# A change to a kernel

A Trainium2 kernel in raw Bass. Each change is traced through the code before it is run; then its result is given, and at the end why.

## The inputs

From the reference program:

~~~python
kernel_name = 'mk_recurrent_d2_jaxref_r8_273d60'
~~~

The reference program's inputs, by name, type and shape:

~~~text
L0_attn_x: float32 [2, 1024, 128]
L0_attn_w_qkv: float32 [128, 3072]
L0_attn_b_qkv: float32 [3072]
L0_attn_w_out: float32 [1024, 128]
L0_attn_b_out: float32 [128]
L0_ffn_router_w: float32 [128, 16]
L0_ffn_router_bias: float32 [16]
L0_ffn_expert_gate_w: float32 [15, 128, 64]
L0_ffn_expert_up_w: float32 [15, 128, 64]
L0_ffn_expert_down_w: float32 [15, 64, 128]
L0_ffn_conv_w: float32 [64, 128, 3]
L0_ffn_shared_up_w: float32 [128, 64]
L0_ffn_shared_down_w: float32 [64, 128]
L1_attn_gamma: float32 [128]
L1_attn_w_qkv: float32 [128, 3072]
L1_attn_w_out: float32 [1024, 128]
L1_ffn_w1_w: float32 [512, 128]
L1_ffn_w1_s: float32 [512]
L1_ffn_w2_w: float32 [512, 128]
L1_ffn_w2_s: float32 [512]
L1_ffn_h1_w: float32 [512, 512]
L1_ffn_h1_s: float32 [512]
L1_ffn_h2_w: float32 [512, 512]
L1_ffn_h2_s: float32 [512]
L1_ffn_w3_w: float32 [128, 512]
L1_ffn_w3_s: float32 [128]
~~~

## The kernel

This version passes the check below. Parts that the changes do not touch are left out, as marked.

~~~python
import math
from contextlib import ExitStack
import concourse.bass as bass
from concourse import mybir
F32 = mybir.dt.float32
F32R = mybir.dt.float32r
ACT = mybir.ActivationFunctionType
ALU = mybir.AluOpType
AX_X = mybir.AxisListType.X
P = 128
SEQS, LEN = 2, 1024
TOKENS = SEQS * LEN
CH = 512
CHUNKS = TOKENS // CH
HALVES = LEN // CH
HEADS, HD = 16, 64
PAIRS = HEADS // 2
STEPS = SEQS * PAIRS
KT = LEN // P
TT = CH // P
EXPERTS = 16
# ... lines 22 to 26 left out
HEAD_W = {"wo": (PAIRS, P), "bq": (2, PAIRS), "bk": (HEADS,), "bv": (HEADS,), "pos": (LEN,), "mask_h": (P,)}
# ... lines 28 to 33 left out
LO = 32
KB = 1024
W_QK = 2 * P
W_V = W_QK + P
class Place:
    def __init__(self, nc, ctx, tag=""):
        self.nc, self.ctx, self.tag = nc, ctx, tag
    def sb(self, name, shape, dt=F32):
        return self.ctx.enter_context(self.nc.sbuf_tensor(self.tag + name, shape, dt))
    def ps(self, name, shape):
        return self.ctx.enter_context(self.nc.psum_tensor(self.tag + name, shape, F32))
    def sem(self, name):
        return self.ctx.enter_context(self.nc.semaphore(self.tag + name))
# ... lines 47 to 49 left out
class Region:
    def __init__(self, nc, start, tag=""):
        self.nc, self.at, self.tag = nc, -(-start // 32) * 32, tag
    def sb(self, name, shape, dt=F32):
        t = self.nc.alloc_sbuf_tensor_at(self.tag + name, shape, dt, offset=self.at)
        self.at += -(-4 * math.prod(shape[1:]) // 32) * 32
        return t
class Const:
    pass
def tile(t):
    return slice(t * P, t * P + P)
def load_head(act, a, w, s_mask, s_bias):
    act.dma_start(w.mask_h[:, :], a["mask"].rearrange("(t h) n -> h t n", h=HEADS)).then_inc(s_mask, 16)
    for s in range(SEQS):
        rows = slice(HD * s, HD * s + HD)
        act.dma_start(w.bk[rows, :], a["bkv0"][0:HD, :]).then_inc(s_bias, 16)
        act.dma_start(w.pos[rows, :], a["pos"][0:HD, :]).then_inc(s_bias, 16)
    for s in range(SEQS):
        rows = slice(HD * s, HD * s + HD)
        for odd in range(2):
            of = slice(HD * odd, HD * odd + HD)
            act.dma_start(w.bq[rows, odd, :], a["bq0"][of, :]).then_inc(s_bias, 16)
BIASES = 4 * SEQS + SEQS
def first_norm(nc, c, a, x, xn, eps, weights_t, moe_raw, moe_w, sel_raw, sel, w, room, at, bank,
# ... lines 74 to 94 left out
    centred, squares = ([room.sb(f"{n}{i}", [P, CH]) for i in range(2)] for n in ("cen", "sq"))
    norm, inverse = (room.sb(n, [P, 2, TT]) for n in ("norm", "inv"))
    s_x = [at.sem(f"s_x{i}") for i in range(CHUNKS)]
    s_ident, s_cols, s_wq, s_wkv, s_wo, s_mask, s_bias, s_l, s_raw = (
        at.sem(n) for n in ("s_ident", "s_cols", "s_wq", "s_wkv", "s_wo0", "s_mask0", "s_bias", "s_l", "s_raw"))
    s_fill, s_mean, s_cen, s_sq, s_var, s_sd, s_rs, s_spread, s_cur = (
        at.sem(n + "0") for n in ("s_fill", "s_mean", "s_cen", "s_sq", "s_var", "s_sd", "s_rs", "s_spread", "s_cur"))
    s_logits, s_lg, s_whi, s_parts, s_route, s_rex, s_turn, s_wt, s_pad = (
        at.sem(n) for n in ("s_logits", "s_lg", "s_whi0", "s_parts", "s_route", "s_rex", "s_turn", "s_wt", "s_pad"))
# ... lines 104 to 106 left out
    PARTS = len(SPLIT)
    ROUTE = {n: i + 1 for i, n in enumerate(("sh0", "sh", "sm", "rsm", "pr", "m8", "m8b", "rep", "two", "two_eps",
                                             "rtwo", "mask", "wt", "cw", "hi", "lo"))}
    MEAN, VAR, SPREAD, LOGITS, TURNED = {0: 2, 1: 3}, 2, {3: 2, 4: 3}, 5, {10: 0, 11: 1, 12: 2, 13: 3}
    def part(t, i):
        size = t.shape[1] // PARTS
        return t[:, i * size:(i + 1) * size]
# ... lines 114 to 117 left out
    def sync(sp):
        for i in ORDER[0:2]:
            sp.dma_start(x[:, i, :], a["x"][:, i * CH:i * CH + CH]).then_inc(s_x[i], 16)
# ... lines 121 to 125 left out
        for i in ORDER[2:]:
            sp.dma_start(x[:, i, :], a["x"][:, i * CH:i * CH + CH]).then_inc(s_x[i], 16)
# ... lines 128 to 156 left out
    def tensor(pe, i):
# ... lines 158 to 170 left out
        elif i in SPREAD:
# ... lines 172 to 181 left out
        else:
            pe.wait_ge(s_route, ROUTE["lo"])
# ... lines 184 to 192 left out
        elif i in SPREAD:
# ... lines 194 to 196 left out
        elif i in TURNED:
# ... lines 198 to 210 left out
    def scalar(act, i):
        if i in MEAN:
            scalar_square(act, MEAN[i])
        elif i == VAR:
            act.wait_ge(s_var, CHUNKS)
            act.activation(norm[:, :, :].rearrange("r p t -> r (p t)"), bank[0][:, 0:2 * TT], ACT.Sqrt, bias=eps[:, :])\
               .then_inc(s_sd, 1)
        elif i == LOGITS + 1:
            act.wait_ge(s_route, ROUTE["sh"])
            act.activation(ex[:, :, :], ex[:, :, :], ACT.Exp).then_inc(s_rex, 1)
        elif i in TURNED:
            k = TURNED[i]
            act.wait_ge(s_turn, k + 1)
            act.activation(weights_t[:, k, :], bank[0], ACT.Copy).then_inc(s_wt, 1)
    def vector_centre(dve, p):
# ... lines 226 to 228 left out
        dve.tensor_tensor(centred[p % 2][:, :], x[:, ORDER[p], :], bank[p if p < 2 else 0], ALU.subtract).then_inc(s_cen, 1)
# ... lines 230 to 247 left out
        elif i in SPREAD:
# ... lines 249 to 254 left out
    def vector(dve, i):
        if i == LOGITS + 1:
# ... lines 257 to 259 left out
            dve.tensor_tensor(ex[:, :, :], lg[:, :, :], wide(top), ALU.subtract).then_inc(s_route, 1)
# ... lines 261 to 290 left out
        elif i == LOGITS + 5:
# ... lines 292 to 296 left out
            dve.wait_ge(s_route, ROUTE["hi"])
            dve.tensor_tensor(cm[:, :, LO:LO + EXPERTS].bitcast(F32R), cw[:, :, :], cm[:, :, E], ALU.subtract)\
# ... lines 299 to 309 left out
    def gpsimd(pool, i):
        if i == 0:
            pool.wait_ge(s_cur, 2)
            pool.tensor_copy(xn[:, 1:CHUNKS:HALVES, 0:HALO], xn[:, 0:CHUNKS:HALVES, CH:CH + HALO])
        if i not in SPLIT:
            return
        j = SPLIT.index(i)
        if j == 0:
            pool.wait_ge(s_raw, 16 * (len(moe_raw) + 1))
        pool.tensor_copy(part(sel, j), part(sel_raw, j))
        for n, (hi, _) in moe_w.items():
            d = pool.tensor_copy(part(hi, j), part(moe_raw[n], j))
        d.then_inc(s_whi, 1)
        pool.wait_ge(s_whi, j + 1)
        for n, (hi, lo) in moe_w.items():
            d = pool.tensor_tensor(part(lo, j), part(moe_raw[n], j), part(hi, j).bitcast(F32), ALU.subtract)
# ... lines 326 to 333 left out
def head_attention(nc, c, xn, w, f, room, at, banks, s_oc):
    s = Const()
    BLK = 128
    BLOCKS = LEN // BLK
    GROUPS, G = 8, 8
    TURN = GROUPS * G
    TURNS = LEN // TURN
    UNIT = 4
    QU = HEADS // UNIT
    UNITS = 3 * QU
    s.TURNS = TURNS
# ... lines 345 to 362 left out
    s_same = at.sem("s_same")
    s_pj, s_qk, s_vo, s_kb = (at.sem(n) for n in ("s_pj", "s_qk", "s_vo", "s_kb"))
    s_score, s_mul, s_red, s_vt, s_vtc, s_wide, s_o = (
        at.sem(n) for n in ("s_score", "s_mul", "s_red", "s_vt", "s_vtc", "s_wide", "s_o"))
    s_top, s_sub, s_ex, s_sum, s_rec, s_prob, s_pt, s_ptc, s_y, s_yc = (
        at.sem(n) for n in ("s_top", "s_sub", "s_ex", "s_sum", "s_rec", "s_prob", "s_pt", "s_ptc", "s_y", "s_yc"))
    def rows(seq):
        return slice(HD * seq, HD * seq + HD)
# ... lines 371 to 374 left out
    FIRST, EACH = 2 * QU, UNITS // 2
    def units(i, of):
        all_units = [divmod(FIRST + i * EACH + u, UNITS) for u in of]
        return [(b, u) for b, u in all_units if b < BLOCKS]
    def tensor_project(pe, b, u):
# ... lines 380 to 392 left out
        for j in range(UNIT):
# ... lines 394 to 400 left out
            for seq in range(SEQS):
                at_token = HALO + b % TT * BLK
                mm = pe.matmul(pj_ps[n % 2][rows(seq), j, :], lhs,
                               xn[:, seq * HALVES + b // TT, at_token:at_token + BLK],
                               start=True, stop=True, skip_group_check=True)
        mm.then_inc(s_pj, 1)
    def tensor_scores(pe, i, half):
# ... lines 408 to 415 left out
        for g in range(GROUPS // 2):
            of = i % 2 * GROUPS + half * GROUPS // 2 + g
            for seq in range(SEQS):
                mm = pe.matmul(s_ps[half][:, seq, tile(g)], q[i // 2 % 2][rows(seq), of, :, :],
                               k[i // 2 % 2][rows(seq), :, of * G:of * G + G], start=True, stop=True)
# ... lines 421 to 429 left out
    def tensor_turn(pe, n):
        pe.wait_ge(s_prob, n + 1)
        pe.wait_ge(s_mul, 2 * min(n + 2, TURNS))
        if n == TURNS - 1:
            pe.wait_ge(s_ptc, n)
        for seq in range(SEQS):
            mm = pe.transpose(p_ps[:, tile(seq)], prob[n % 2][:, seq, :, :], c.ident[:, :])
        mm.then_inc(s_pt, 1)
    def tensor_out(pe, n, r, part):
        if part == 0:
# ... lines 440 to 447 left out
        for t in (2 * part, 2 * part + 1):
            for seq in range(SEQS):
                for odd in range(2):
                    mm = pe.matmul(o_ps[r][rows(odd), t, seq, :], vt[n % 2][:, r * G // 2 + t, rows(seq)],
                                   wide[r][:, seq, t, PAIRS * odd:PAIRS * odd + PAIRS, :],
                                   start=True, stop=True, skip_group_check=True)
        if part:
# ... lines 455 to 462 left out
    def tensor_begin(pe):
        for u in range(FIRST):
# ... lines 465 to 519 left out
    def vector_begin(dve):
        dve.wait_ge(f.s_bias, 16 * BIASES)
        for u in range(FIRST):
# ... lines 523 to 547 left out
    def vector_last(dve):
        n = TURNS - 1
        dve.wait_ge(s_top, n + 1)
        dve.tensor_tensor(ex[n % 2][:, :, :, :], sc[n % 2][:, :, :, :], over_heads(top[n % 2]), ALU.subtract)\
# ... lines 552 to 572 left out
    def scalar_out(act, n, r):
# ... lines 574 to 576 left out
        act.activation(o[:, r * G // 2:r * G // 2 + G // 2, :, :, :].rearrange("r t s p g -> r (t s p g)"),
                       o_ps[r][:, :, :, :].rearrange("r t s n -> r (t s n)"), ACT.Copy).then_inc(s_oc, 1)
    def scalar_values(act, i, half):
# ... lines 580 to 582 left out
        act.activation(vt[i % 2][:, half * G // 2:half * G // 2 + G // 2, :].rearrange("r t n -> r (t n)"), x_ps[half],
                       ACT.Copy).then_inc(s_vtc, 1)
# ... lines 585 to 587 left out
    def scalar_turned(act, n):
        if n >= 1:
            act.wait_ge(s_wide, 2 * n)
        act.wait_ge(s_pt, n + 1)
        act.activation(pt[:, :, :, :].rearrange("r s h t -> r (s h t)"), p_ps, ACT.Copy).then_inc(s_ptc, 1)
    def scalar_y(act, n):
        act.wait_ge(s_y, n + 1)
        tokens = c.y[:, :].rearrange("r (s b o g t) -> r s b o g t", s=SEQS, t=G, g=GROUPS, o=BLK // TURN)
        act.activation(tokens[:, :, n // 2, n % 2, :, :].rearrange("r s g t -> r t s g"),
                       y_ps.rearrange("r s n -> r (s n)").rearrange("r (t s g) -> r t s g", s=SEQS, t=G),
                       ACT.Copy).then_inc(s_yc, 1)
    def scalar(act, i):
        if i == 0:
            act.wait_ge(f.s_bias, 16 * BIASES)
        if i >= 1:
            scalar_exp(act, i - 1)
        for b, u in units(i, (0, 1, 2, 3)):
            scalar_project(act, b, u)
        if i >= 2:
            scalar_out(act, i - 2, 0)
        for b, u in units(i, (4, 5)):
            scalar_project(act, b, u)
        if i >= 2:
            scalar_out(act, i - 2, 1)
        scalar_values(act, i, 0)
        scalar_values(act, i, 1)
        if i >= 1:
            scalar_turned(act, i - 1)
        if i >= 2:
            scalar_y(act, i - 2)
        f.scalar(act, i)
# ... lines 619 to 639 left out
    def gpsimd(pool, i):
        n = i - 1
        if 0 <= n:
            pool.wait_ge(s_top, n + 1)
            pool.tensor_tensor(ex[n % 2][:, :, :, :], sc[n % 2][:, :, :, :], over_heads(top[n % 2]), ALU.subtract)\
# ... lines 645 to 666 left out
def experts(nc, c, f, head, x, xn, xr, xr_hi, xr_lo, eps, weights_t, moe_w, sel, at, only, keep):
    s = Const()
    banks = at.banks(*((n, [P, CH]) for n in ("g_ps0", "u_ps0", "g_ps1", "u_ps1", "w_ps0", "w_ps1", "y_ps", "n_ps")))
    g_ps, u_ps, w_ps = ([banks[i][:, :] for i in of] for of in ((0, 2), (1, 3), (4, 5)))
    y_ps, n_ps = (t[:, :] for t in banks[6:])
    x_hi, x_lo = ([only.sb(f"xm_{part}{i}", [P, HALO + CH], F32R) for i in range(2)] for part in ("hi", "lo"))
    sg, su = ([only.sb(f"{n}{i}", [P, CH]) for i in range(2)] for n in ("sg", "su"))
    RING = 4
    h = [only.sb(f"h{i}", [P, CH]) for i in range(RING)]
    h_hi, h_lo = ([only.sb(f"h{i}{part}", [P, CH], F32R) for i in range(RING)] for part in ("hi", "lo"))
    gcol = keep.sb("gcol", [P, 1])
    own, gate, res, new = (keep.sb(n, [P, CH]) for n in ("own", "gate", "res", "new"))
    centred, squares, rsquares = (keep.sb(n, [P, CH]) for n in ("n1cen", "n1sq", "r1sq"))
    norm, inverse, rnorm, rclip, rinverse = (keep.sb(n, [P, TT]) for n in ("n1norm", "n1inv", "r1norm", "r1clip", "r1inv"))
    s_g, s_u, s_w, s_sg, s_su, s_h, s_hhi, s_hlo, s_y = (
        at.sem(n) for n in ("s_g", "s_u", "s_w", "s_sg", "s_su", "s_h", "s_hhi", "s_hlo", "s_y"))
    s_xhi, s_xlo, s_w8, s_own, s_sum, s_gate, s_gated, s_new = (
        at.sem(n) for n in ("s_xhi", "s_xlo", "s_w8", "s_own", "s_sum", "s_gate", "s_gated", "s_new"))
    s_mean, s_cen, s_sq, s_var, s_sd, s_rs, s_spread, s_xn = (
        at.sem(n) for n in ("s_mean", "s_cen", "s_sq", "s_var", "s_sd", "s_rs", "s_spread", "s_xn"))
    s_rsq, s_rvar, s_rsd, s_rclip, s_rrs, s_rspread, s_xr, s_xrhi, s_xrlo = (
        at.sem(n) for n in ("s_rsq", "s_rvar", "s_rsd", "s_rclip", "s_rrs", "s_rspread", "s_xr", "s_xrhi", "s_xrlo"))
    s_gcol = at.sem("s_gcol")
# ... lines 690 to 699 left out
    now = slice(HALO, HALO + CH)
    def tensor_norm(pe, kn, name):
        if name == "mean":
            if kn == 0:
                pe.wait_ge(head.s_yc, head.TURNS)
# ... lines 705 to 730 left out
    def scalar_norm(act, kn, name):
# ... lines 732 to 746 left out
        elif name == "xr_hi":
            act.wait_ge(s_xr, kn + 1)
            act.activation(xr_hi[:, kn, :], xr[:, kn, :], ACT.Copy).then_inc(s_xrhi, 1)
    def vector_norm(dve, kn, name):
# ... lines 751 to 754 left out
        elif name == "gated":
            dve.wait_ge(s_gate, kn + 1)
            dve.scalar_tensor_tensor(out=new[:, :], in0=c.y[:, kn * CH:kn * CH + CH], scalar=c.cols[:, 0:1],
# ... lines 758 to 761 left out
        elif name == "cen":
            dve.wait_ge(s_mean, kn + 1)
            dve.tensor_tensor(centred[:, :], x[:, kn, :], n_ps, ALU.subtract).then_inc(s_cen, 1)
# ... lines 765 to 781 left out
        elif name == "xr_lo":
            dve.wait_ge(s_xrhi, kn + 1)
            dve.tensor_tensor(xr_lo[:, kn, :], xr[:, kn, :], xr_hi[:, kn, :].bitcast(F32), ALU.subtract)\
               .then_inc(s_xrlo, 1)
    def tensor_gates(pe, n):
        def product(to, w, e, k, cut, first, last):
            hi, lo = hi_lo(w, e)
            pe.matmul(to, hi, x_hi[k % 2][:, cut], start=first, stop=False)
            pe.matmul(to, lo, x_hi[k % 2][:, cut], start=False, stop=False)
            return pe.matmul(to, hi, x_lo[k % 2][:, cut], start=False, stop=last)
# ... lines 792 to 796 left out
        if n == 1:
            pe.wait_ge(head.s_vtc, 2 * head.TURNS)
        if n >= 2:
            pe.wait_ge(s_sg, n - 1)
        mm = product(g_ps[n % 2], "wg", e, k, now, True, e < EPAIRS - 1)
        if e == EPAIRS - 1:
            product(g_ps[n % 2], "wc", 0, k, slice(0, CH), False, False)
            mm = product(g_ps[n % 2], "wc", 1, k, slice(1, 1 + CH), False, True)
# ... lines 805 to 808 left out
    def tensor_weights(pe, n):
# ... lines 810 to 812 left out
        if n == 1:
            pe.wait_ge(head.s_ptc, head.TURNS)
# ... lines 815 to 817 left out
    def tensor(pe, n):
# ... lines 819 to 823 left out
        if 0 <= t < ALL:
            k_y, e_y = t // EPAIRS, t % EPAIRS
            if t == 0:
                pe.wait_ge(head.s_oc, 2 * head.TURNS - 1)
# ... lines 828 to 830 left out
            hi, lo = hi_lo("wd", e_y)
            r = t % RING
            pe.matmul(y_ps, hi, h_hi[r][:, :], start=e_y == 0, stop=False)
            pe.matmul(y_ps, lo, h_hi[r][:, :], start=False, stop=False)
            pe.matmul(y_ps, hi, h_lo[r][:, :], start=False, stop=e_y == EPAIRS - 1).then_inc(s_y, 1)
# ... lines 836 to 841 left out
    def scalar_x(act):
        act.activation(x_hi[0][:, :], xn[:, 0, :], ACT.Copy).then_inc(s_xhi, 1)
    def scalar(act, n):
        k, e = n // EPAIRS, n % EPAIRS
        if n < ALL:
            if n >= 2:
                act.wait_ge(s_su, n - 1)
            act.wait_ge(s_g, n + 1)
            act.activation(sg[n % 2][:, :], g_ps[n % 2], ACT.Silu).then_inc(s_sg, 1)
        t = n - 1
        if 0 <= t < ALL:
            r = t % RING
            if t >= RING:
                act.wait_ge(s_y, t - RING + 1)
            act.wait_ge(s_h, t + 1)
            act.activation(h_hi[r][:, :], h[r][:, :], ACT.Copy).then_inc(s_hhi, 1)
        if e == 2 and k + 1 < CHUNKS:
            if k >= 1:
                act.wait_ge(s_u, k * EPAIRS)
            act.activation(x_hi[(k + 1) % 2][:, :], xn[:, k + 1, :], ACT.Copy).then_inc(s_xhi, 1)
        kn, names = norms(n)
        for name in names:
            scalar_norm(act, kn, name)
    def vector_x(dve):
        dve.wait_ge(s_xhi, 1)
        dve.tensor_tensor(x_lo[0][:, :], xn[:, 0, :], x_hi[0][:, :].bitcast(F32), ALU.subtract).then_inc(s_xlo, 1)
# ... lines 868 to 888 left out
    def gpsimd(pool, n):
        k, e = n // EPAIRS, n % EPAIRS
        t = n - 1
        if 0 <= t < ALL:
# ... lines 893 to 896 left out
            pool.tensor_tensor(h_lo[r][:, :], h[r][:, :], h_hi[r][:, :].bitcast(F32), ALU.subtract).then_inc(s_hlo, 1)
        if e == 2 and k + 1 < CHUNKS:
            pool.wait_ge(s_xhi, k + 2)
            pool.tensor_tensor(x_lo[(k + 1) % 2][:, :], xn[:, k + 1, :], x_hi[(k + 1) % 2][:, :].bitcast(F32),
                               ALU.subtract).then_inc(s_xlo, 1)
# ... lines 902 to 906 left out
    s.s_cen, s.s_sd, s.s_xn, s.s_rsd, s.s_xr, s.s_xrlo = s_cen, s_sd, s_xn, s_rsd, s_xr, s_xrlo
    return s
def second_attention(nc, c, head, e, a, xr, xr_hi, xr_lo, early, pairs, late, at):
    s = Const()
    w_raw = early.sb("w_raw", [P, PAIRS, W_V])
    wo = early.sb("wo", [P, PAIRS, P])
    diag = early.sb("diag_all", [P, LEN])
    q_max = early.sb("q_max", [P, LEN], F32R)
    minus = early.sb("minus", [P, P], F32R)
# ... lines 916 to 923 stand in the diff
    acc = late.sb("acc", [P, HALVES, 2, CH])
    o_sum, rden, o_n = (late.sb(n, [P, HALVES, CH]) for n in ("o_sum", "rden", "o_n"))
    st_ps, mx_ps, o_ps, pj_ps = at.banks(("st_ps", [P, 2, 2, CH]), ("mx_ps", [P, 2, CH]), ("o_ps", [P, CH]),
                                         ("pj_ps", [P, CH]))
    s_fill, s_rowfill, s_w, s_wo, s_whi, s_wlo = (
        at.sem(n) for n in ("s_fill", "s_rowfill", "s_w1", "s_wo", "s_whi1", "s_wlo"))
    s_pj, s_first = at.sem("s_pj"), at.sem("s_first")
    s_st, s_exp, s_acc, s_pv = (at.sem(n) for n in ("s_st", "s_exp", "s_acc", "s_pv"))
# ... lines 932 to 937 stand in the diff
    INVERT = {(6, 0): (0, 0, 0), (6, 1): (0, 1, 0), (0, 0): (0, 2, -1), (1, 0): (0, 3, -1),
              (2, 0): (1, 0, -1), (2, 1): (1, 1, -1), (4, 0): (1, 2, -1), (4, 1): (1, 3, -1)}
    QK = (("qk", 0, 0), ("qk", 1, 0), ("qk", 1, 1), ("qk", 0, 1))
    BEFORE = (QK[0], QK[1], QK[2], ("tr", 1), QK[3], ("v", 0), ("out", 1), ("tr", 0))
    AFTER = {1: ("den", 1), 2: ("out", 0), 5: ("den", 0), 6: ("v", 1)}
    AHEAD = {**{u: 1 for u in QK}, ("v", 0): 1, ("v", 1): 1, ("tr", 0): 1, ("tr", 1): 0, ("den", 0): 0,
             ("den", 1): -1, ("out", 0): -1, ("out", 1): -1}
    MX = [(i, keys) for first in (0, TT) for keys in range(2) for i in range(first, first + TT)]
    LAST = CHUNKS - 1
# ... lines 947 to 949 left out
    def before(m, b):
        q = m + AHEAD[BEFORE[b]]
        return (q, BEFORE[b]) if 0 <= q < STEPS else None
    def after(m, b):
# ... lines 954 to 956 left out
        return (q, AFTER[b]) if 0 <= q < STEPS else None
    def norm_at(m, b):
        return [(LAST, ("norm", n)) for n in NORMS_AT.get((m, b), ()) if n in ("mean", "var", "spread", "rvar", "rspread")]
    turns = [(0, QK[2]), (0, QK[3]), (0, ("v", 0)), (0, ("v", 1)), (0, ("tr", 0))]
    turns += [u for m in range(STEPS + 1) for b in range(BATCHES)
# ... lines 962 to 964 left out
    def maximum(m, b, second):
        n = 2 * (BATCHES * (m + 1) + b - 3) + second
        return (n // 16, n % 16) if 0 <= n < 16 * STEPS else None
    def half_of(half):
        return slice(half * CH, half * CH + CH)
    def rows(h):
        return slice(HD * h, HD * h + HD)
    def chunk(q, half):
        return q // PAIRS * HALVES + half
    def sync(sp):
        sp.wait_ge(head.s_yc, head.TURNS)
# ... lines 976 to 982 left out
    def bank_free(pe, turn):
# ... lines 984 to 987 left out
        if u[0] == "qk":
            pe.wait_ge(s_lo, 4 * q + QK.index(u) + 1)
# ... lines 990 to 1007 left out
    def tensor_unit(pe, q, u):
        p = q % PAIRS
        to = pj_ps[:, :]
        if (q, u) == (0, QK[0]):
            pe.wait_ge(e.s_sg, e.ALL - 1)
            to = st_ps[:, 0, 0, :]
        elif (q, u) == (0, QK[1]):
# ... lines 1015 to 1018 left out
        if u[0] == "qk":
            _, t, half = u
            if u == QK[0] and q < PAIRS:
                pe.wait_ge(s_wlo, q + 1)
            if u == QK[0] and q % PAIRS == 0:
                pe.wait_ge(e.s_xrlo, chunk(q, 1) + 1)
            hi, lo = xr_hi[:, chunk(q, half), :], xr_lo[:, chunk(q, half), :]
            pe.matmul(to, w_hi[:, p, tile(t)], hi, start=True, stop=False)
            pe.matmul(to, w_hi[:, p, tile(t)], lo, start=False, stop=False)
            mm = pe.matmul(to, w_lo[:, p, tile(t)], hi, start=False, stop=True)
        elif u[0] == "v":
            for i in range(TT):
                for h in range(2):
                    mm = pe.matmul(pj_ps[rows(h), tile(i)], xr[:, chunk(q, u[1]), i * P + h * HD:i * P + h * HD + HD],
                                   w_raw[:, p, W_QK:W_V], start=True, stop=True, skip_group_check=True)
        elif u[0] == "tr":
            pe.wait_ge(s_row, 2 * q + u[1] + 1)
            for h in range(2):
                mm = pe.matmul(pj_ps[rows(h), 0:P], mx_row[:, h, :], c.ident[:, :], start=True, stop=True,
                               skip_group_check=True)
        elif u[0] == "den":
            half = u[1]
            pe.wait_ge(s_acc, ADDS * q + 7 * (half + 1))
            for h in range(2):
                mm = pe.matmul(pj_ps[rows(h), :], c.ones[:, 0:HD], acc[:, half, h, :],
                               start=True, stop=True, skip_group_check=True)
        else:
# ... lines 1046 to 1049 left out
            for h in range(2):
                mm = pe.matmul(pj_ps[rows(h), :], wo[:, p, rows(h)], o_n[:, half, :], start=True, stop=True,
                               skip_group_check=True)
        mm.then_inc(s_first if q == 0 and u in QK[:2] else s_pj, 1)
    def maxima_banks(q, n):
        return st_ps[:, 2 - n % 3, :, :] if q == 0 and n < 8 and n % 3 else mx_ps[:, :, :]
    def tensor_maxima(pe, q, n):
        i, keys = MX[n]
        if n in (0, 4, 8):
            pe.wait_ge(s_hi, 4 * q + {0: 2, 4: 3, 8: 4}[n])
        if q == 0 and n < 3:
# ... lines 1061 to 1063 left out
            elif n == 2:
                pe.wait_ge(s_lo, 2)
        elif q == 0 and n < 8:
            pe.wait_ge(s_mxr, n - 2)
        else:
            pe.wait_ge(s_mxr, 16 * q + n)
        to = maxima_banks(q, n)
        for h in range(2):
            mm = pe.matmul(to[:, h, :], q_hi[q % 2][rows(h), tile(i)], k_hi[q % 2][rows(h), half_of(keys)],
                           start=True, stop=True)
        mm.then_inc(s_mx, 1)
    def tensor_scores(pe, m, slot):
# ... lines 1076 to 1093 stand in the diff
        if slot == 0:
            pe.wait_ge(s_v, 2 * m + 2)
        if j == 0:
            if m or half:
                pe.wait_ge(s_osum, 2 * m + half)
            else:
                pe.wait_ge(e.s_sum, CHUNKS)
        pe.wait_ge(s_exp, 16 * m + slot + 1)
        for h in range(2):
            mm = pe.matmul(o_ps[rows(h), :], v_cur[:, m % 2, j, rows(h)], prob[:, (16 * m + slot) % RING, h, :],
                           start=(j == 0), stop=(j == KT - 1), skip_group_check=True)
        mm.then_inc(s_pv, 1)
    def tensor_begin(pe):
        tensor_unit(pe, 0, QK[0])
        tensor_unit(pe, 0, QK[1])
        e.tensor(pe, e.ALL)
        tensor_unit(pe, 0, QK[2])
# ... lines 1111 to 1114 left out
        tensor_unit(pe, 0, QK[3])
# ... lines 1116 to 1124 left out
    def tensor(pe, m, b):
# ... lines 1126 to 1128 left out
        if m < STEPS:
# ... lines 1130 to 1138 left out
        if 0 <= last < 16 * STEPS:
# ... lines 1140 to 1146 left out
    def scalar_split(act, p):
        act.wait_ge(s_w, 16 * PAIRS)
        act.activation(w_hi[:, p, :], w_raw[:, p, 0:W_QK], ACT.Copy).then_inc(s_whi, 1)
    def qk_bank(q, u):
        return st_ps[:, 0, u[1], :] if q == 0 and u in QK[:2] else pj_ps[:, :]
    def scalar_unit(act, q, u):
        if u[0] == "qk":
            _, t, half = u
            if u == QK[0] and q >= 2:
                act.wait_ge(s_st, 16 * (q - 1))
            if q == 0 and u in QK[:2]:
                act.wait_ge(s_first, t + 1)
# ... lines 1159 to 1164 stand in the diff
            act.wait_ge(s_pj, count_of[q, u])
            act.activation(v_cur[:, q % 2, TT * u[1]:TT * u[1] + TT, :],
                           pj_ps[:, :].rearrange("p (t n) -> p t n", t=TT), ACT.Copy).then_inc(s_v, 1)
        elif u[0] == "den":
            half = u[1]
            if q:
# ... lines 1171 to 1176 stand in the diff
        act.wait_ge(s_pv, 16 * q + KT * (half + 1))
        act.activation(o_sum[:, half, :], o_ps[:, :], ACT.Copy).then_inc(s_osum, 1)
    def scalar_begin(act):
        scalar_unit(act, 0, QK[0])
        scalar_unit(act, 0, QK[1])
# ... lines 1182 to 1187 stand in the diff
        scalar_unit(act, 0, ("v", 1))
    def scalar(act, m, b):
        if m < STEPS:
            for slot in (2 * b, 2 * b + 1):
                n = 16 * m + slot
                act.wait_ge(s_st, n + 1)
                if n >= RING:
                    old = n - RING
                    act.wait_ge(s_pv, old + 1)
                    act.wait_ge(s_acc, ADDS * (old // 16) + 7 * (old % 16 // KT) + max(1, old % KT))
                act.activation(prob[:, n % RING, :, :], st_ps[:, slot % 2, :, :], ACT.Exp, scale=SCALE).then_inc(s_exp, 1)
        for name in NORMS_AT.get((m, b), ()):
# ... lines 1200 to 1205 stand in the diff
            scalar_keep(act, m - 1, 1)
        if after(m, b):
            scalar_unit(act, *after(m, b))
    def vector_start(dve):
        dve.wait_ge(head.s_yc, head.TURNS)
        dve.memset(mx_row[:, :, :], 0.0).then_inc(s_rowfill, 1)
        dve.memset(mx_part[:, :, :, :], 0.0).then_inc(s_rowfill, 1)
    def vector_split(dve, p):
        dve.wait_ge(s_whi, p + 1)
# ... lines 1215 to 1223 stand in the diff
        dve.tensor_tensor(q_max[:, half_of(half)].rearrange("p (i n) -> p i n", i=TT),
                          pj_ps[:, 0:P].unsqueeze(1).to_broadcast([P, TT, P]),
                          diag[:, half_of(half)].rearrange("p (i n) -> p i n", i=TT), ALU.mult).then_inc(s_max, 1)
    def vector_add_out(dve, q, u):
        half = u[1]
        if q % PAIRS:
            dve.wait_ge(s_out, 2 * (q - 1) + half + 1)
        dve.wait_ge(s_pj, count_of[q, u])
        y = c.y[:, q // PAIRS * LEN + half * CH:q // PAIRS * LEN + half * CH + CH]
# ... lines 1233 to 1245 left out
    def vector_invert(dve, m, b, place):
        if (b, place) not in INVERT:
            return
        half, n, ahead = INVERT[b, place]
        q = m + ahead
        if not 0 <= q < STEPS:
# ... lines 1252 to 1254 left out
        part = rden[:, half, tile(n)]
        dve.reciprocal(part, part).then_inc(s_rcp, 1)
# ... lines 1257 to 1261 left out
        dve.tensor_tensor(o_n[:, half, :], o_sum[:, half, :], rden[:, half, :], ALU.mult).then_inc(s_on, 1)
    def vector_begin(dve):
        vector_low(dve, 0, QK[0])
        vector_low(dve, 0, QK[1])
        dve.wait_ge(s_rowfill, 2)
        vector_maxima(dve, 0, 0)
        vector_maxima(dve, 0, 1)
        vector_low(dve, 0, QK[2])
        vector_maxima(dve, 0, 2)
# ... lines 1271 to 1276 stand in the diff
        vector_spread_max(dve, 0, ("tr", 0))
        vector_maxima(dve, 0, 8)
        vector_maxima(dve, 0, 9)
    def vector(dve, m, b):
        first, second = maximum(m, b, 0), maximum(m, b, 1)
        if first:
            vector_maxima(dve, *first)
        vector_invert(dve, m, b, 0)
        if b and after(m, b - 1) and AFTER[b - 1][0] == "out":
            vector_add_out(dve, *after(m, b - 1))
        for name in NORMS_AT.get((m, b), ()):
            e.vector_norm(dve, LAST, name)
        at_b = before(m, b)
        if at_b and at_b[1][0] == "tr":
            vector_spread_max(dve, *at_b)
        if second:
            vector_maxima(dve, *second)
        if at_b and at_b[1][0] == "qk":
            vector_low(dve, *at_b)
# ... lines 1296 to 1301 stand in the diff
            vector_normalize(dve, m - 1, 1)
    def gpsimd_start(pool):
        pool.wait_ge(head.s_yc, head.TURNS)
        pool.memset(diag[:, :], 0.0).then_inc(s_fill, 1)
        pool.memset(minus[:, :].bitcast(F32), -1.0).then_inc(s_fill, 1)
    def gpsimd(pool, m, slot):
        half, j = slot // KT, slot % KT
        if j == 0:
            return
# ... lines 1311 to 1327 left out
    s.V_END, s.V_HALF = count_of[STEPS - 1, ("v", 1)], count_of[PAIRS - 1, ("v", 1)]
    s.ADDS_END = ADDS * STEPS
    return s
def last_network(nc, c, e, t2, a, x, xn, out, raw, at, token_places, weight_place, pair_place, raw_place, late_place):
# ... lines 1332 to 1337 left out
    x_hi, x_lo = (pair_place.sb(n, [P, CH], F32R) for n in ("x_hi", "x_lo"))
    RING = 3
    whole = [late_place.sb(f"whole{i}", [P, CH]) for i in range(RING)]
    act_hi, act_lo = ([[place.sb(f"act{i}{m}{part}", [P, CH], F32R) for m in range(HT)]
                       for i, place in enumerate((first, late_place, late_place))]
                      for part, first in (("hi", pair_place), ("lo", raw_place)))
    sg = [raw_place.sb(f"sgm{i}", [P, CH]) for i in range(2)]
    gate, res, fin = (late_place.sb(n, [P, CH]) for n in ("gate_m", "res_m", "fin"))
    BANKS = 7
    bank = at.banks(*((f"bank{i}", [P, CH]) for i in range(BANKS + 1)))
    s_raw, s_hi_w, s_lo_w = at.sem("s_raw2"), at.sem("s_hi_w"), at.sem("s_lo_w")
    s_full = [at.sem(f"s_full{i}") for i in range(BANKS)]
    s_sg, s_t, s_a, s_hi, s_hi_a, s_lo = (at.sem(n) for n in ("s_sgm", "s_t", "s_a", "s_him", "s_hi_a", "s_lom"))
    s_xhi, s_xlo, s_last, s_gate, s_mul, s_fin, s_store = (
        at.sem(n) for n in ("s_xhim", "s_xlom", "s_last", "s_gatem", "s_mul", "s_fin", "s_store"))
# ... lines 1353 to 1357 left out
    def use(k, layer, m, second=0):
# ... lines 1359 to 1373 left out
    def sync_out(sp):
        for k in range(CHUNKS):
            sp.wait_ge(s_fin, k + 1)
            sp.dma_start(out[:, k * CH:k * CH + CH], fin[:, :]).then_inc(s_store, 16)
        sp.wait_ge(s_store, 16 * CHUNKS)
    def product(pe, to, n, t, cut, hi, lo, first, last):
        pe.matmul(to[:, :], w_hi[n][t][:, cut], hi[:, :], start=first, stop=False)
        pe.matmul(to[:, :], w_lo[n][:, t, cut], hi[:, :], start=False, stop=False)
        return pe.matmul(to[:, :], w_hi[n][t][:, cut], lo[:, :], start=False, stop=last)
    def bank_free(pe, b, n):
        if n == 0:
            if b < 4:
                pe.wait_ge(t2.s_exp, 16 * STEPS)
            elif b < 6:
                pe.wait_ge(t2.s_mxr, 16 * STEPS)
            else:
                pe.wait_ge(t2.s_osum, 2 * STEPS)
# ... lines 1391 to 1407 left out
    def tensor_hidden(pe, k, layer, m):
# ... lines 1409 to 1411 left out
        for j in range(HT):
            if k == 0 and m == 0 and j == 0:
                pe.wait_ge(s_lo_w, cut_by[w])
            if m == 0:
                pe.wait_ge(s_lo, whole_no(k, layer - 1, j) + 1)
            mm = product(pe, bank[b], w, j, tile(m), act_hi[layer - 1][j], act_lo[layer - 1][j], j == 0, j == HT - 1)
        mm.then_inc(s_full[b], 1)
    def tensor_last(pe, k):
        for j in range(HT):
            if j == 0:
                if k == 0:
                    pe.wait_ge(s_lo_w, cut_by["m3"])
                    pe.wait_ge(t2.s_out, 2 * STEPS)
                else:
                    pe.wait_ge(s_gate, k)
            pe.wait_ge(s_lo, whole_no(k, 2, j) + 1)
            mm = product(pe, bank[BANKS], "m3", j, slice(0, P), act_hi[2][j], act_lo[2][j], j == 0, j == HT - 1)
        mm.then_inc(s_last, 1)
    def scalar_split(act, i):
# ... lines 1431 to 1436 left out
        act.activation(w_hi[n][t][:, :], raw[n][:, t, :], ACT.Copy).then_inc(s_hi_w, 1)
    def gpsimd_split(pool, i):
        n, t = tiles[i]
        pool.wait_ge(s_hi_w, i + 1)
        pool.tensor_tensor(w_lo[n][:, t, :], raw[n][:, t, :], w_hi[n][t][:, :].bitcast(F32), ALU.subtract).then_inc(s_lo_w, 1)
    def scalar_cut(act, k, m):
# ... lines 1443 to 1446 left out
        act.activation(act_hi[0][m][:, :], whole[whole_no(k, 0, m) % RING][:, :], ACT.Copy).then_inc(s_hi, 1)
# ... lines 1448 to 1457 left out
    def scalar_hidden(act, k, layer, m):
        b, n = use(k, layer, m)
        w_no = whole_no(k, layer, m)
        act.wait_ge(s_lo, w_no - RING + 1)
        act.wait_ge(s_full[b], n + 1)
        act.activation(whole[w_no % RING][:, :], bank[b][:, :], ACT.Gelu, scale=col(1 + layer, m)).then_inc(s_a, 1)
# ... lines 1464 to 1468 left out
    def vector_x(dve, k):
        if k == 0:
            dve.wait_ge(t2.s_pj, t2.V_END)
            dve.wait_ge(t2.s_st, 16 * (STEPS - 1))
# ... lines 1473 to 1477 left out
        dve.tensor_tensor(x_lo[:, :], xn[:, k, HALO:], x_hi[:, :].bitcast(F32), ALU.subtract).then_inc(s_xlo, 1)
    def vector_cut(dve, k, m):
        dve.wait_ge(s_hi, k * HT + m + 1)
        dve.tensor_tensor(act_lo[0][m][:, :], whole[whole_no(k, 0, m) % RING][:, :], act_hi[0][m][:, :].bitcast(F32),
                          ALU.subtract).then_inc(s_lo, 1)
    def vector_first(dve, k, m):
        b, n = use(k, 0, m, 1)
        w_no = whole_no(k, 0, m)
        if w_no >= RING:
            dve.wait_ge(s_lo, w_no - RING + 1)
        else:
            dve.wait_ge(t2.s_st, 16 * STEPS)
        dve.wait_ge(s_full[b], n + 1)
        dve.wait_ge(s_sg, k * HT + m + 1)
        dve.scalar_tensor_tensor(out=whole[w_no % RING][:, :], in0=bank[b][:, :], scalar=col(1, m), in1=sg[m % 2][:, :],
# ... lines 1493 to 1497 left out
    def vector_hidden(dve, k, layer, m):
        w_no = whole_no(k, layer, m)
        if m == 0 and layer == 1:
# ... lines 1501 to 1503 left out
            else:
                dve.wait_ge(t2.s_pv, 16 * STEPS)
# ... lines 1506 to 1509 left out
        hi = act_hi[layer][m]
        dve.tensor_copy(hi[:, :], whole[w_no % RING][:, :]).then_inc(s_hi_a, 1)
        dve.wait_ge(s_hi_a, k * 2 * HT + (layer - 1) * HT + m + 1)
        dve.tensor_tensor(act_lo[layer][m][:, :], whole[w_no % RING][:, :], hi[:, :].bitcast(F32), ALU.subtract)\
           .then_inc(s_lo, 1)
    def vector_last(dve, k):
# ... lines 1516 to 1518 left out
        dve.tensor_tensor(res[:, :], c.y[:, k * CH:k * CH + CH], gate[:, :], ALU.mult).then_inc(s_mul, 1)
# ... lines 1520 to 1530 left out
def two_layers(nc, a, out):
    with ExitStack() as ctx:
        at = Place(nc, ctx)
# ... lines 1534 to 1539 left out
        x = at.sb("x", [P, CHUNKS, CH])
        xn = at.sb("xn", [P, CHUNKS, HALO + CH])
        eps = at.sb("eps", [P, 1])
        XR = nc.sbuf_base
        xr = at.sb("xr", [P, CHUNKS, CH])
        xr_hi, xr_lo = (at.sb(n, [P, CHUNKS, CH], F32R) for n in ("xr_hi", "xr_lo"))
        room = Region(nc, XR)
        w = Const()
        w.wq, w.wkv = room.sb("head_wq", [P, HEADS, HD]), room.sb("head_wkv", [P, HEADS, P])
        FIRST = nc.sbuf_base
        room = Region(nc, FIRST)
        weights_t = room.sb("weights_t", [CW, CHUNKS, CH], F32R)
        moe_w, moe_raw = {}, {}
        for n, size in MOE_W.items():
            hi, start = room.sb(f"{n}_hi", [P, size], F32R), room.at
            moe_w[n] = hi, room.sb(f"{n}_lo", [P, size], F32R)
            moe_raw[n] = Region(nc, start).sb(f"{n}_raw", [P, size])
        start = room.at
        sel = room.sb("sel", [CW, (EPAIRS + 1) * P], F32R)
        sel_raw = Region(nc, start).sb("sel_raw", [CW, (EPAIRS + 1) * P])
        HEAD = room.at
        room = Region(nc, HEAD, "ha_")
        banks, = at.banks(("ha_banks", [P, 8, CH]))
        s_oc = at.sem("ha_s_oc")
        first = first_norm(nc, c, a, x, xn, eps, weights_t, moe_raw, moe_w, sel_raw, sel, w, room, at,
                           [banks[:, n, :] for n in (6, 7)], s_oc)
        head = head_attention(nc, c, xn, w, first, room, Place(nc, ctx, "ha_"), banks, s_oc)
        w.wo, w.bq, w.bk, w.bv, w.pos, w.mask_h = (room.sb("head_" + n, [P, *size]) for n, size in HEAD_W.items())
# ... lines 1568 to 1574 stand in the diff
        behind = Region(nc, late.at)
        raw = {n: behind.sb(f"{n}_w", [P, of, size]) for n, (of, size) in MLP_W.items()}
# ... lines 1577 to 1583 stand in the diff
        END = STEPS - 1
        def split_at(m, b):
            if m == END:
                return end.EARLY + b
            return m - PAIRS if b == 4 and 0 <= m - PAIRS < end.EARLY else None
        with nc.Block() as block:
            @block.sync
            def _(sp):
                first.sync(sp)
                t2.sync(sp)
                end.sync_raw(sp)
                end.sync_out(sp)
            @block.tensor
            def _(pe):
                first.tensor_begin(pe)
                head.tensor_begin(pe)
                for i in range(TURNS):
# ... lines 1601 to 1608 stand in the diff
                head.tensor_outs(pe, TURNS - 1, 0)
                head.tensor_outs(pe, TURNS - 1, 1)
                e.tensor(pe, 2)
                head.tensor_y(pe, TURNS - 1)
                for n in range(3, e.ALL):
                    e.tensor(pe, n)
                t2.tensor_begin(pe)
                for m in range(STEPS):
                    for b in range(BATCHES):
                        t2.tensor(pe, m, b)
                t2.tensor(pe, STEPS, 0)
                end.tensor_first(pe, 0, 0)
                end.tensor_first(pe, 0, 1)
                t2.tensor(pe, STEPS, 1)
                end.tensor_first(pe, 0, 2)
                t2.tensor(pe, STEPS, 2)
# ... lines 1625 to 1627 left out
                t2.tensor(pe, STEPS, 6)
# ... lines 1629 to 1634 left out
                        for m in range(HT):
                            if (k, layer) != (0, 1) or m >= 2:
                                end.tensor_hidden(pe, k, layer, m)
                end.tensor_last(pe, CHUNKS - 1)
            @block.scalar
            def _(act):
                first.scalar_begin(act)
                for i in range(TURNS - 1):
                    head.scalar(act, i)
# ... lines 1644 to 1655 stand in the diff
                head.scalar_y(act, TURNS - 1)
                for n in range(3, e.ALL):
                    e.scalar(act, n)
                    if SPLIT <= n < SPLIT + PAIRS:
                        t2.scalar_split(act, n - SPLIT)
                t2.scalar_begin(act)
                for m in range(STEPS):
                    for b in range(BATCHES):
                        t2.scalar(act, m, b)
                        if split_at(m, b) is not None:
                            end.scalar_split(act, split_at(m, b))
                t2.scalar(act, STEPS, 0)
                end.scalar_first(act, 0, 0)
                end.scalar_first(act, 0, 1)
                t2.scalar(act, STEPS, 1)
# ... lines 1671 to 1682 left out
            def _(dve):
# ... lines 1684 to 1687 left out
                for i in range(TURNS - 1):
                    head.vector(dve, i)
                e.vector_x(dve)
                head.vector(dve, TURNS - 1)
# ... lines 1692 to 1699 left out
                for m in range(STEPS):
# ... lines 1701 to 1703 left out
                t2.vector(dve, STEPS, 0)
                end.vector_first(dve, 0, 0)
                t2.vector(dve, STEPS, 1)
                end.vector_first(dve, 0, 1)
                t2.vector(dve, STEPS, 2)
                end.vector_first(dve, 0, 2)
                t2.vector(dve, STEPS, 3)
                t2.vector(dve, STEPS, 4)
                t2.vector(dve, STEPS, 5)
                end.vector_first(dve, 0, 3)
                t2.vector(dve, STEPS, 6)
# ... lines 1715 to 1726 left out
            def _(pool):
                first.gpsimd_begin(pool)
                head.gpsimd_begin(pool)
                for i in range(TURNS):
                    head.gpsimd(pool, i)
                for n in (TURNS - 2, TURNS - 1):
# ... lines 1733 to 1738 left out
                for m in range(STEPS):
# ... lines 1740 to 1743 left out
def kernel(**inputs):
# ... lines 1745 to 1778 left out
    for n in ("w1", "w2", "h1", "h2"):
        cols.append(i[f"L1_ffn_{n}_s"].reshape(HT, P).T)
# ... lines 1781 to 1789 left out
    for e in range(EXPERTS):
        rows = [e, LO + e] if e < EXPERTS - 1 else [EXPERTS]
        sel[rows, e // 2, (e % 2) * HD:(e % 2 + 1) * HD] = 1.0
# ... lines 1793 to 1795 left out
    angle = np.arange(LEN, dtype=f)[:, None] * steps
    pos = np.zeros((LEN, HD), f)
    pos[:, 0::2], pos[:, 1::2] = np.sin(angle), np.cos(angle)
    a["pos"] = np.zeros((P, LEN), f)
# ... lines 1800 to 1811 left out
    return r.results[0]["out"].T.reshape(SEQS, LEN, P)
~~~

## The check

Each version is built for the chip and then run in the instruction-level simulator with its race detector on. The run must end, and the outputs must be finite and agree with the reference within bounds. A version can fail by a data race, a semaphore race, a deadlock, NaN or inf, wrong values, a read of memory that it has not written, or a refusal by the build. The simulator fills memory that was never written with NaN and refuses most reads of bytes that still belong to an earlier tile.

## Change 1, to the kernel above

~~~diff
--- before.py
+++ after.py
@@ -916,8 +916,14 @@
     mx_part = early.sb("mx_part", [P, 2, KT, 2])
     mx_row = early.sb("mx_row", [P, 2, HD])
     w_hi, w_lo = (pairs.sb(n, [P, PAIRS, W_QK], F32R) for n in ("w_hi", "w_lo"))
-    q_hi, q_lo, k_hi, k_lo = ([place.sb(n, [P, LEN], F32R) for place in (pairs, late)]
-                              for n in ("q_hi", "q_lo", "k_hi", "k_lo"))
+    TWO = 2 * P
+    q_hi, q_lo, k_hi, d_hi = ([place.sb(n, [P, size], F32R) for place in (pairs, late)]
+                              for n, size in (("q_hi", LEN), ("q_lo", LEN), ("k_hi", LEN), ("d_hi", LEN - TWO)))
+    d_all, d_lo = [], []
+    for place in (pairs, late):
+        d_all.append(Region(nc, place.at).sb("d_all", [P, LEN]))
+        d_lo.append(place.sb("d_lo", [P, LEN], F32R))
+    k_all = early.sb("k_all", [P, LEN - TWO])
     v_cur = late.sb("v_cur", [P, 2, KT, P])
     RING = 6
     prob = late.sb("prob", [P, RING, 2, CH])
@@ -932,6 +938,7 @@
     s_mx, s_mxr, s_row, s_max = (at.sem(n) for n in ("s_mx", "s_mxr", "s_row", "s_max"))
     s_hi, s_lo, s_v, s_den, s_osum, s_rcp, s_on, s_out = (
         at.sem(n) for n in ("s_hi", "s_lo", "s_v", "s_den", "s_osum", "s_rcp", "s_on", "s_out"))
+    s_kall, s_dhi, s_dlo = (at.sem(n) for n in ("s_kall", "s_dhi", "s_dlo"))
     BATCHES = 8
     ADDS = 14
     RCPS = 4
@@ -1076,18 +1083,26 @@
         half, j = slot // KT, slot % KT
         if j == 0:
             pe.wait_ge(s_max, 2 * m + half + 1)
+            if half == 0:
+                pe.wait_ge(s_dlo, m + 1)
         if m or slot >= 2:
             pe.wait_ge(s_exp, 16 * m + slot - 1)
         st = st_ps[:, slot % 2, :, :]
-        qh, ql, kh, kl = (t[m % 2] for t in (q_hi, q_lo, k_hi, k_lo))
+        qh, ql, kh, dh, dl = (t[m % 2] for t in (q_hi, q_lo, k_hi, d_hi, d_lo))
+        fresh = j < 2
+        if fresh:
+            for h in range(2):
+                pe.matmul(st[:, h, :], minus[rows(h), :], q_max[rows(h), half_of(half)], start=True, stop=True)
+        upper = kh[:, tile(j)] if fresh else dh[:, tile(j - 2)]
         for h in range(2):
-            pe.matmul(st[:, h, :], kh[rows(h), tile(j)], qh[rows(h), half_of(half)], start=True, stop=False)
+            pe.matmul(st[:, h, :], upper[rows(h), :], qh[rows(h), half_of(half)], start=False, stop=False,
+                      skip_group_check=True)
         for h in range(2):
-            pe.matmul(st[:, h, :], kh[rows(h), tile(j)], ql[rows(h), half_of(half)], start=False, stop=False)
+            pe.matmul(st[:, h, :], upper[rows(h), :], ql[rows(h), half_of(half)], start=False, stop=False,
+                      skip_group_check=True)
         for h in range(2):
-            pe.matmul(st[:, h, :], kl[rows(h), tile(j)], qh[rows(h), half_of(half)], start=False, stop=False)
-        for h in range(2):
-            mm = pe.matmul(st[:, h, :], minus[rows(h), :], q_max[rows(h), half_of(half)], start=False, stop=True)
+            mm = pe.matmul(st[:, h, :], dl[rows(h), tile(j)], qh[rows(h), half_of(half)], start=False, stop=True,
+                           skip_group_check=True)
         mm.then_inc(s_st, 1)
     def tensor_outputs(pe, m, slot):
         half, j = slot // KT, slot % KT
@@ -1159,6 +1174,12 @@
             else:
                 act.wait_ge(s_pj, count_of[q, u])
             act.activation((k_hi if t else q_hi)[q % 2][:, half_of(half)], qk_bank(q, u), ACT.Copy).then_inc(s_hi, 1)
+            if t:
+                if q and half == 0:
+                    act.wait_ge(s_lo, 4 * (q - 1) + 3)
+                size = TWO if half else CH
+                act.activation(k_all[:, half * CH:half * CH + size], qk_bank(q, u)[:, 0:size], ACT.Copy)\
+                   .then_inc(s_kall, 1)
         elif u[0] == "v":
             if u[1] == 0 and q >= 2:
                 act.wait_ge(s_pv, 16 * (q - 1))
@@ -1171,6 +1192,9 @@
                 act.wait_ge(s_on, 2 * (q - 1) + half + 1)
             act.wait_ge(s_pj, count_of[q, u])
             act.activation(rden[:, half, :], pj_ps[:, :], ACT.Copy).then_inc(s_den, 1)
+    def scalar_differences(act, q):
+        act.wait_ge(s_lo, 4 * q + 3)
+        act.activation(d_hi[q % 2][:, :], d_all[q % 2][:, TWO:], ACT.Copy).then_inc(s_dhi, 1)
     def scalar_keep(act, q, half):
         if q:
             act.wait_ge(s_on, 2 * (q - 1) + half + 1)
@@ -1182,6 +1206,7 @@
         e.scalar(act, e.ALL)
         scalar_unit(act, 0, QK[2])
         scalar_unit(act, 0, QK[3])
+        scalar_differences(act, 0)
         e.scalar_norm(act, LAST, "gate")
         act.wait_ge(e.s_y, e.ALL)
         scalar_unit(act, 0, ("v", 0))
@@ -1200,6 +1225,8 @@
             e.scalar_norm(act, LAST, name)
         if before(m, b):
             scalar_unit(act, *before(m, b))
+        if b == 3 and m + 1 < STEPS:
+            scalar_differences(act, m + 1)
         if b == 4 and m < STEPS:
             scalar_keep(act, m, 0)
         if b == 0 and m >= 1:
@@ -1215,9 +1242,22 @@
         dve.tensor_tensor(w_lo[:, p, :], w_raw[:, p, 0:W_QK], w_hi[:, p, :].bitcast(F32), ALU.subtract).then_inc(s_wlo, 1)
     def vector_low(dve, q, u):
         _, t, half = u
-        dve.wait_ge(s_hi, 4 * q + QK.index(u) + 1)
-        hi, lo = (part[q % 2][:, half_of(half)] for part in ((k_hi, k_lo) if t else (q_hi, q_lo)))
-        dve.tensor_tensor(lo, qk_bank(q, u), hi.bitcast(F32), ALU.subtract).then_inc(s_lo, 1)
+        whole = qk_bank(q, u)
+        if t == 0:
+            dve.wait_ge(s_hi, 4 * q + QK.index(u) + 1)
+            dve.tensor_tensor(q_lo[q % 2][:, half_of(half)], whole, q_hi[q % 2][:, half_of(half)].bitcast(F32),
+                              ALU.subtract).then_inc(s_lo, 1)
+        elif half == 0:
+            dve.wait_ge(s_kall, 2 * q + 1)
+            dve.tensor_tensor(d_lo[q % 2][:, 0:TWO], whole[:, 0:TWO], k_hi[q % 2][:, 0:TWO].bitcast(F32), ALU.subtract)
+            dve.tensor_tensor(d_all[q % 2][:, TWO:CH], whole[:, TWO:], k_all[:, 0:TWO], ALU.subtract).then_inc(s_lo, 1)
+        else:
+            dve.wait_ge(s_kall, 2 * q + 2)
+            dve.tensor_tensor(d_all[q % 2][:, CH:], whole, k_all[:, TWO:], ALU.subtract).then_inc(s_lo, 1)
+    def vector_differences(dve, q):
+        dve.wait_ge(s_dhi, q + 1)
+        dve.tensor_tensor(d_lo[q % 2][:, TWO:], d_all[q % 2][:, TWO:], d_hi[q % 2][:, :].bitcast(F32), ALU.subtract)\
+           .then_inc(s_dlo, 1)
     def vector_spread_max(dve, q, u):
         half = u[1]
         dve.wait_ge(s_pj, count_of[q, u])
@@ -1271,6 +1311,7 @@
         vector_maxima(dve, 0, 3)
         e.vector_norm(dve, LAST, "sum")
         vector_low(dve, 0, QK[3])
+        vector_differences(dve, 0)
         for n in range(4, 8):
             vector_maxima(dve, 0, n)
         dve.wait_ge(s_wo, 16 * (2 + PAIRS))
@@ -1296,6 +1337,8 @@
         if at_b and at_b[1][0] == "out":
             vector_add_out(dve, *at_b)
         vector_invert(dve, m, b, 1)
+        if b == 3 and m + 1 < STEPS:
+            vector_differences(dve, m + 1)
         if b == 1 and m >= 1:
             vector_normalize(dve, m - 1, 0)
         if b == 5 and m >= 1:
@@ -1568,7 +1611,7 @@
         only = Region(nc, HEAD)
         keep = Region(nc, HEAD + 41 * KB)
         pairs = Region(nc, HEAD + 56 * KB)
-        early = Region(nc, HEAD + 90 * KB)
+        early = Region(nc, HEAD + 91 * KB)
         late = Region(nc, FIRST)
         e = experts(nc, c, first, head, x, xn, xr, xr_hi, xr_lo, eps, weights_t, moe_w, sel, at, only, keep)
         t2 = second_attention(nc, c, head, e, a, xr, xr_hi, xr_lo, early, pairs, late, at)
@@ -1577,7 +1620,7 @@
         WEIGHTS = late.at
         token_places = [[Region(nc, XR + 8 * KB * i + 4 * KB * half) for half in range(2)] for i in range(3)]
         end = last_network(nc, c, e, t2, a, x, xn, out, raw, at, token_places, Region(nc, WEIGHTS), Region(nc, HEAD + 56 * KB),
-                           Region(nc, HEAD + 90 * KB), Region(nc, FIRST))
+                           Region(nc, HEAD + 91 * KB), Region(nc, FIRST))
         BATCHES, TURNS = t2.BATCHES, head.TURNS
         STARTED = 4
         SPLIT = 8
@@ -1601,8 +1644,8 @@
                     head.tensor(pe, i)
                 e.tensor(pe, 0)
                 head.tensor_outs(pe, TURNS - 2, 0)
+                head.tensor_turn(pe, TURNS - 1)
                 head.tensor_outs(pe, TURNS - 2, 1)
-                head.tensor_turn(pe, TURNS - 1)
                 e.tensor_gates(pe, 1)
                 head.tensor_y(pe, TURNS - 2)
                 e.tensor_weights(pe, 1)
@@ -1644,12 +1687,12 @@
                 e.scalar_x(act)
                 head.scalar(act, TURNS - 1)
                 head.scalar_exp(act, TURNS - 1)
+                e.scalar(act, 0)
                 head.scalar_out(act, TURNS - 2, 0)
-                e.scalar(act, 0)
+                head.scalar_turned(act, TURNS - 1)
                 head.scalar_out(act, TURNS - 2, 1)
-                head.scalar_turned(act, TURNS - 1)
+                e.scalar(act, 1)
                 head.scalar_y(act, TURNS - 2)
-                e.scalar(act, 1)
                 head.scalar_out(act, TURNS - 1, 0)
                 head.scalar_out(act, TURNS - 1, 1)
                 e.scalar(act, 2)
~~~

### Trace

1. The hunks, in order.
- `q_hi, q_lo, k_hi` keep LEN. New are `d_hi` (768 wide), `d_all` aliased on `d_lo`, both per place, and `k_all` (768) in `early`. `k_lo` is gone.
- New semaphores `s_kall, s_dhi, s_dlo`.
- `tensor_scores`: the minus product opens the bank for j<2; later tiles accumulate onto the bank from slot-2.
- `scalar_unit`: a second ACT copy into `k_all`. New `scalar_differences`, in begin and at b==3.
- `vector_low` is split by t and half. New `vector_differences`, in begin and at b==3.
- `early` and the raw place move from 90 to 91 KB.
- PE: `tensor_turn(TURNS-1)` comes before `tensor_outs(TURNS-2, 1)`.
- ACT: `e.scalar(0)`, `scalar_turned(TURNS-1)` and `e.scalar(1)` move earlier.

2. Space in `pairs`. w_hi+w_lo take 16 KB, q_hi, q_lo and k_hi 12, d_hi 3, d_lo 4: 35 KB. From HEAD+56 this ends exactly at HEAD+91, the new `early`. `d_all` comes from a separate Region at `place.at` and consumes nothing.

3. Top of SBUF. `early` holds 12288+4096+4096+4096+512+128+512+3072 = 28800 bytes. With MoE sizes inferred (hi and lo of 4096 three times, plus about 2048), HEAD-FIRST is near 39424. FIRST is near 50400 from x, xn, xr*3, y and small constants. The sum is near 211800 against about 208 KiB. Lines 22-26 and 1534-1539 are left out, so this is an estimate; it fits narrowly, and no printed line shows overflow.

4. `late` grows from 68 to 71 KB. v_cur is at 19-27, prob 27-51, acc 51-59, the three o buffers 59-71. These cover expert weights and `only` buffers. ACT waits `act.wait_ge(e.s_y, e.ALL)` before v_cur and prob, so all expert products have read their operands. q=1 buffers come later still. MLP raw tiles shift by 3 KB behind it; `MLP_W` and the waits in `sync_raw` are left out, so their clearance from `keep` and `pairs` is not established.

5. End-network aliases. `whole` (0-6 KB) waits `t2.s_st` 16*STEPS. act_hi[1] at 6-14 now covers q_lo, k_hi and d_hi; act_hi[2] at 14-22 covers d_hi, d_lo and v_cur. Printed `dve.wait_ge(t2.s_pv, 16 * STEPS)` lies behind all scores. The raw-place buffers take 12 KB, exactly w_raw, and do not reach k_all.

6. Difference arithmetic. Half 0 stores k[0:512] in k_all[0:512]; half 1 stores k[512:768] in k_all[512:768]. `d_all[256:512] = whole[256:] - k_all[0:256]` is k[t]-k[t-256]. `d_all[512:1024] = whole - k_all[256:768]` is the same difference. d_lo[0:256] is k minus k_hi. For j=2, dh tile 0 pairs with dl tile 2; for j=7, dh tile 5 ends at 768. All are in bounds and agree.

7. PSUM chain. Does bank slot%2 hold tile j-2 of the same half? KT=8 is even, so slot%2 = j%2: yes. At slots 0, 1, 8 and 9 the minus matmul has start=True for each h, covering 128 partitions and 512 columns of one whole bank. By the Trainium skill's page on PSUM, first_mm sets the written bits and a matmul without it adds where they are set; ACT reads do not change them. So j=2 gives score(0) + (k2-k0)q = score(2), the maximum subtracted once. Each h owns a bank, so row tiles do not share one. In maxima, `q == 0 and n < 8 and n % 3` uses st_ps, before the scores; nothing printed writes these banks between slots.

8. Can PE add before ACT has read slot-2? `pe.wait_ge(s_exp, 16 * m + slot - 1)`: at m=0 slot 2 this is 1, which is exp of slot 0 done. At m=3 slot 8 it is 55, which is slot 6 (n=54) done. Closed.

9. Operand readiness. Slot 0 waits `s_dlo` m+1. DVE increments that after `s_dhi` m+1, which ACT raises after `s_lo` 4m+3. QK[0], QK[1], QK[2] each raise s_lo once, although QK[1] issues two DVE ops. The first has no increment; the increment on the second covers it, as VectorE is strict FIFO and the two ops stream in turn. q_lo's second half (QK[3]) is low at b=4, before the b=7 maximum spread that PE waits for through `s_max`.

10. k_all reuse: ACT at q, half 0 waits s_lo 4(q-1)+3, the end of QK[2] of q-1. k_all[256:512] is read in QK[2] after `s_kall` 2q+2. d_lo[q%2] reuse: ACT waited `s_st` 16(q-1) at QK[0], and s_kall follows it, so DVE is behind the scores of q-2. d_hi follows the same chain.

11. In-place d_all and d_lo: DVE overwrites d_all[256:] only after s_dhi, after ACT's read. Elementwise with equal addresses, one ascending order is safe; `tensor_tensor` has no two-port mode. Each DVE op has at most one PSUM input and equal start partitions. DVE reads the projection bank only after s_kall, so ACT and DVE do not meet there. PE reuses it after s_lo (`4 * q + QK.index(u) + 1`); maxima n=2 waits s_lo 2 for the st_ps use.

12. Deadlock in the loop? ACT at (m,3) waits s_lo 4(m+1)+3, raised by DVE at (m,2). That needs s_kall, raised by ACT at (m,2), and maxima from PE up to n=15 of q=m. PE needs at most exps ACT has already issued. DVE at (m,3) then waits s_dhi m+2, which ACT supplies without further DVE work. In begin, low QK[2] precedes ACT's wait for s_lo 3, and QK[3] is already issued. At m=STEPS-1 both calls are skipped. m=0 prepares q=1; begin prepares q=0.

13. The reordered tail, PE. turn(T-1) waits s_prob T (exp(T-1) is issued earlier on ACT), s_mul 2T and s_ptc T-1 (turned(T-2) is inside `head.scalar(T-1)`). ACT's `scalar_turned(T-1)` waits s_wide 2(T-1), whose wide buffers were freed by outs(T-3), and s_pt T, which PE reaches after outs(T-2,0). No cycle.

14. ACT: `e.scalar(0)` waits s_g 1 from `e.tensor(0)`, before outs(T-2,0) in both versions. `e.scalar(1)` waits s_g 2, after turn and outs(T-2,1), and s_h 1. DVE's order there is left out; turned(T-1) now precedes it, so s_ptc users are served. y(T-2) needs both outs of T-2, already issued. No printed dependency on scalar_y(T-2) precedes s_h.

15. Do early writes hit head buffers? h_hi[0] cannot lie on `o`, as scalar_out(T-1) wrote `o` after it before too. sg[0] now precedes completion of outs(T-2,0); only vt of T-2, first half, would matter. The head layout is left out. x_hi is already written at HEAD before the last turn, which suggests dead space there.

16. Forecast. No fault is established. The riskiest new access is the accumulation onto a bank after its exp, closed by the `s_exp` wait and the start=True minus product. Residual risk is space and the hidden layouts at the reordered tail. A pass is expected.

Verdict before the run: it passes the check (chance of passing: 80 in 100).

### Result

The version passed the check.

## Why change 1 passed

A near version failed with a data race:

~~~text
PsumBankConflict: PSUM bank conflict (core 0): DVE READ(st_ps) and the earlier Activation READ(st_ps) both use PSUM bank 1, partitions 0-31, and nothing orders them: the earlier instruction is Activation instruction #358 and engine DVE is only synchronized with Activation instructions through #357.
Prior Instruction I-9042 : ACT Activation out=[dt.float32@k_all_177_set:[[768, 128], [1, 512]]] in=[dt.float32@st_ps_set+512:[[2048, 128], [1, 512]], 0, 1, 0] func=ActivationFunctionType.Copy  update:S[s_kall]++1
[cut]
~~~

From that version to this one:

~~~diff
--- before.py
+++ after.py
@@ -1093,5 +1093,5 @@
         if fresh:
             for h in range(2):
-                pe.matmul(st[:, h, :], minus[rows(h), :], q_max[rows(h), half_of(half)], start=True, stop=False)
+                pe.matmul(st[:, h, :], minus[rows(h), :], q_max[rows(h), half_of(half)], start=True, stop=True)
         upper = kh[:, tile(j)] if fresh else dh[:, tile(j - 2)]
         for h in range(2):
@@ -1244,11 +1244,11 @@
         _, t, half = u
         whole = qk_bank(q, u)
-        dve.wait_ge(s_hi, 4 * q + QK.index(u) + 1)
         if t == 0:
+            dve.wait_ge(s_hi, 4 * q + QK.index(u) + 1)
             dve.tensor_tensor(q_lo[q % 2][:, half_of(half)], whole, q_hi[q % 2][:, half_of(half)].bitcast(F32),
                               ALU.subtract).then_inc(s_lo, 1)
         elif half == 0:
+            dve.wait_ge(s_kall, 2 * q + 1)
             dve.tensor_tensor(d_lo[q % 2][:, 0:TWO], whole[:, 0:TWO], k_hi[q % 2][:, 0:TWO].bitcast(F32), ALU.subtract)
-            dve.wait_ge(s_kall, 2 * q + 1)
             dve.tensor_tensor(d_all[q % 2][:, TWO:CH], whole[:, TWO:], k_all[:, 0:TWO], ALU.subtract).then_inc(s_lo, 1)
         else:
~~~

The tightest new spot is the projection bank. For a k half, ACT now reads it twice, first into `k_hi` (`s_hi`) and then into `k_all` (`s_kall`), and DVE then reads it in `vector_low`. The rule, stated by the message and by the Trainium skill's PSUM page, is that two engines may not use one bank and quadrant unordered, two reads included.

The passing code puts `dve.wait_ge(s_kall, 2 * q + 1)` before both DVE reads of half 0. ACT issues the `k_all` copy after the `k_hi` copy and ScalarE is strict FIFO, so this one wait also covers `k_hi`. `QK[1]` raises `s_kall` first for each q and `QK[2]` second, so 2q+1 and 2q+2 are the right counts.

The near version waited only on `s_hi` before the `d_lo` subtraction and took the `s_kall` wait after it. Its message fits. ACT #358 is the `k_all` copy of 512 columns from `st_ps_set+512`, bank 1, the bank of (q=0, `QK[1]`). DVE was ordered only through #357, which is likely the `k_hi` copy. The DVE instruction is cut from the message, but the printed code leaves only the first subtraction, the only `QK[1]` read of that bank ahead of the moved wait. The diff's other change, `stop=True` on the minus matmul, touches neither of these reads.

On a chip. No chip run of this version is shown, and a pass in the simulator leaves that open.

The trace in hindsight. The forecast was right. Step 11 decided the bank question. Its words "DVE reads the projection bank only after s_kall" are false for q halves, where `t == 0` waits `s_hi` at 4q + index + 1; ACT reads those halves once, so the conclusion stands. The pass settles, in the simulator, the doubts on space (step 3), on shifted regions (steps 4 and 5) and on the reordered tail (steps 13 to 15). Steps 3, 4, 13, 14 and 15 rested partly on left-out lines, and step 5 on an inferred `HT`. Step 6's tile pairing and step 8's 55 recount correctly.

To carry over. When a change adds a second read of a PSUM bank on one engine, check that what the other engine's first access to that bank waits on covers the last read, not only the first.
